# A change to a kernel

A Trainium2 kernel in raw Bass. Each change is traced through the code before it is run; then its result is given, and at the end why.

## The inputs

The reference program's inputs, by name, type and shape:

~~~text
L0_attn_x: float32 [8, 2048, 512]
L0_attn_log_A: float32 [512, 64]
L0_attn_B_param: float32 [512, 64]
L0_attn_C: float32 [512, 64]
L0_attn_D: float32 [512]
L0_ffn_ln_g: float32 [512]
L0_ffn_ln_b: float32 [512]
L0_ffn_w_qkv_l: float32 [512, 1536]
L0_ffn_w_out_l: float32 [512, 512]
L0_ffn_null_q: float32 [512]
L0_ffn_rt_q: float32 [1, 512]
L0_ffn_rt_kv: float32 [1, 512]
L0_ffn_rms_g: float32 [512]
L0_ffn_w_q_h: float32 [512, 512]
L0_ffn_w_kv_h: float32 [512, 8, 128]
L0_ffn_null_kv: float32 [2, 8, 64]
L0_ffn_w_out_h: float32 [512, 512]
~~~

## The kernel

This version passes the check below. Parts that the changes do not touch are left out, as marked.

~~~python
from contextlib import ExitStack
import numpy as np
import concourse.bass as bass
import concourse.mybir as mybir
F32 = mybir.dt.float32
I32 = mybir.dt.int32
U32 = mybir.dt.uint32
BF16 = mybir.dt.bfloat16
F32R = mybir.dt.float32r
ALU = mybir.AluOpType
ACT = mybir.ActivationFunctionType
AX_X = mybir.AxisListType.X
AX_XY = mybir.AxisListType.XY
P = 128
BATCH, SEQ, DIM, STATE = 8, 2048, 512, 64
HEADS, DH = 8, 64
HDH = HEADS * DH
QKV = 3 * HDH
WIN = 64
PAIRS = HEADS // 2
CHUNK = P
NCH = SEQ // CHUNK
TILES = BATCH * NCH
KC = DIM // P
# ... lines 25 to 27 left out
NQ, NKV = 512, 1024
# ... lines 29 to 35 left out
def open_tensors(nc, ctx, dtype=F32):
    def sb(name, shape, dt=dtype):
        return ctx.enter_context(nc.sbuf_tensor(name, shape, dt))
    def ps(name, shape, dt=dtype):
        return ctx.enter_context(nc.psum_tensor(name, shape, dt))
    def sem(name):
        return ctx.enter_context(nc.semaphore(name))
# ... lines 43 to 59 left out
def prepare_phase(nc, x, log_A, B_param, C, D, keep, kpad, first_group, cb_wide, new_sem, spent):
# ... lines 61 to 63 left out
    with ExitStack() as ctx:
        sb, ps, _ = open_tensors(nc, ctx)
# ... lines 66 to 72 left out
        raw = sb("raw", [P, 3, 2, P])
# ... lines 74 to 101 left out
        with nc.Block() as block:
            @block.sync
            def _(sp):
                for n, a in enumerate((log_A, B_param, C)):
                    rows = a.rearrange("(h p two) n -> p h (two n)", p=P, two=2)
# ... lines 107 to 119 left out
            def _(pool):
# ... lines 121 to 129 left out
            def _(pe):
# ... lines 131 to 146 left out
            def _(act):
# ... lines 148 to 165 left out
            def _(v):
# ... lines 167 to 210 left out
    step(nc.vector.scalar_tensor_tensor(out=mean[:, :], in0=sums[:, :, 1], scalar=float(rest), in1=sums[:, :, 0],
                                        op0=ALU.mult, op1=ALU.add))
# ... lines 213 to 216 left out
    step(nc.vector.scalar_tensor_tensor(out=tmp[:, :], in0=sums[:, :, 1], scalar=float(rest), in1=sums[:, :, 0],
                                        op0=ALU.mult, op1=ALU.add))
    step(nc.vector.tensor_reduce(tmp2[:, :], bn[:, :, :, 2::3], AX_XY, ALU.add))
    step(nc.vector.scalar_tensor_tensor(out=tmp[:, :], in0=tmp[:, :], scalar=P / 2, in1=tmp2[:, :],
                                        op0=ALU.mult, op1=ALU.add))
# ... lines 222 to 228 left out
def conv_homes(sb):
    cols = NCH * BATCH
# ... lines 231 to 244 left out
def conv_phase(nc, x, keep, kpad, x2, homes, xg, first_in, x2_out, load_weights, new_sem, spent):
# ... lines 246 to 248 left out
    with ExitStack() as ctx:
        sb, ps, _ = open_tensors(nc, ctx)
# ... lines 251 to 275 left out
        with nc.Block() as block:
            @block.sync
            def _(sp):
# ... lines 279 to 301 left out
            def _(v):
                HALF = SUB // 2
                def normalise(g, sub, it, par, h):
                    src = xg[g % 2][:, :, :, columns(sub * SUB + h * HALF, HALF)].rearrange("p c b d -> p b c d")
                    dst = xn[par][:, h * HALF:(h + 1) * HALF, :]
                    nc.vector.tensor_tensor(dst.rearrange("p d (b c) -> p b c d", c=NCH), src, spread(mean[:, :], [NCH, BATCH], [1, NCH], [0, HALF]),
                                            ALU.subtract).then_inc(norm_step, 1)
                    v.wait_ge(norm_step, it * 2 + h + 1)
                    nc.vector.tensor_tensor(dst, dst, by_column(rstd), ALU.mult).then_inc(normed, 1)
# ... lines 311 to 375 left out
            def _(act):
# ... lines 377 to 381 left out
                def keep_tails(it):
                    wait(act, states_summed, it * 2)
                    for h in range(2):
                        act.wait_ge(tails_turned, it * 2 + h + 1)
                        nc.scalar.activation(tail[:, 4 * h:4 * h + 4, :], ps_tail[:, 4 * h:4 * h + 4, :],
                                             ACT.Identity).then_inc(tails_made, 1)
# ... lines 388 to 392 left out
                def turn_toep(it):
                    act.wait_ge(toep_in, it * 16 + 16)
                    nc.scalar.activation(toep[it % 2][:, :, :], toep_back[:, :, ::-1], ACT.Identity).then_inc(toep_made, 1)
# ... lines 396 to 413 left out
            def _(pool):
# ... lines 415 to 429 left out
            def _(pe):
# ... lines 431 to 451 left out
                def make_y(it, par):
                    pe.wait_ge(toep_made, it + 1)
                    pe.wait_ge(scanned, it + 1)
                    for h in range(2):
# ... lines 456 to 462 left out
                        for i in range(4):
                            for f in pair:
                                q, mine = f % 2 * 4 + i, slice(f // 2 * STATE, (f // 2 + 1) * STATE)
# ... lines 466 to 481 left out
def light_weights_phase(nc, raws, raw_in, w, x2, last_group, x2_out, spent):
    with ExitStack() as ctx:
        sb, ps, sem = open_tensors(nc, ctx)
        g_col, b_col, null_row, raw_rt, raw, raw_o = raws
# ... lines 486 to 491 left out
        made, hi_made, dve = (sem(f"lw_{n}") for n in "made hi dve".split())
# ... lines 493 to 497 left out
        with nc.Block() as block:
            @block.gpsimd
            def _(pool):
# ... lines 501 to 503 left out
            def _(sp):
                for c in range(NCH):
                    store_chunk(sp, x2, last_group, x2_out, DIM // P - 1, c)
                for stored in x2_out:
                    sp.wait_ge(stored, 16 * NCH // 4 * (DIM // P))
            @block.tensor
            def _(pe):
# ... lines 511 to 522 left out
            def _(v):
                v.wait_ge(raw_in, RAWS_IN)
                nc.vector.tensor_scalar(g_q[:, :], g_col[:, :], DH ** -0.5, None, ALU.mult).then_inc(dve, 1)
# ... lines 526 to 540 left out
                nc.vector.tensor_tensor(w["out_lo"][:, :, :], raw_o[:, :, :], w["out_hi"][:, :, :].bitcast(F32),
                                        ALU.subtract).then_inc(dve, 1)
                nc.vector.tensor_reduce(rt_mean[:, :], raw_rt, AX_X, ALU.add).then_inc(dve, 1)
                v.wait_ge(dve, RT_SUM)
                nc.vector.tensor_scalar(rt_mean[:, :], rt_mean[:, :], 1.0 / DIM, None, ALU.mult).then_inc(dve, 1)
# ... lines 546 to 553 left out
            def _(act):
# ... lines 555 to 561 left out
                nc.scalar.activation(w["out_hi"][:, :, :], raw_o[:, :, :], ACT.Identity).then_inc(hi_made, 1)
ROUTES = 2
NULL_COLS = 72
ROWS = ROUTES * BATCH
QB, KVB = NQ // P, NKV // P
RING = 8
GT = 4
FIRST = 8
LOOK = 5
STAT_AT = ((0, 1), (2,), (3, 4), (5,))
SLOTS = 6
PER_SEQ = NCH // GT * SLOTS
BIG_BIT = 30
GROUP = GT * P
def product(nc, out, left, right, first=True, last=True):
    (lh, ll), (rh, rl) = left, right
    nc.tensor.matmul(out, lh, rh, start=first, stop=False)
    nc.tensor.matmul(out, lh, rl, start=False, stop=False)
    return nc.tensor.matmul(out, ll, rh, start=False, stop=last)
# ... lines 581 to 592 left out
def light_phase(nc, x2, out, w, keep, s_all, cut, ahead, tables):
# ... lines 594 to 596 left out
    with ExitStack() as ctx:
        sb, ps, sem = open_tensors(nc, ctx)
# ... lines 599 to 618 left out
        xt_hi = sb("l_xt_hi", [P, KC, RING * P], F32R)
        xt_lo = sb("l_xt_lo", [P, KC, RING * P], F32R)
# ... lines 621 to 634 left out
        ps_s = ps("l_ps_s", [P, 2, PAIRS, 2 * P])
# ... lines 636 to 665 left out
        SIDE, MAIN, BOTH = slice(0, WIN), slice(WIN, WIN + P), slice(0, WIN + P)
        def key_runs(j, win):
            at, end = j % RING * P, RING * P
# ... lines 669 to 706 left out
        def rounds(g, j, b):
            if not isinstance(g, int):
                first = j // 2 * 3 + j % 2 * 2
# ... lines 710 to 726 left out
        with nc.Block() as block:
            @block.sync
            def _(sp):
# ... lines 730 to 737 left out
                for slot in range(SLOTS):
                    sp.dma_start(ahead[:, slot, :], x2_t[FIRST + slot]).then_inc(ahead_in[slot], 16)
                sp.wait_ge(x_normed, 1)
                sp.dma_start(xin[:, 0, :], x2_t[2]).then_inc(x_in[0], 16)
                def body(g, j, live, b, routing=False):
# ... lines 743 to 757 left out
                    if not routing:
                        for slot, k in tiles_ahead(j, b):
# ... lines 760 to 762 left out
                            sp.dma_start(ahead[:, slot, :], x2_t[b * PER_SEQ + (FIRST + k + SLOTS)]).then_inc(ahead_in[slot], 16)
# ... lines 764 to 767 left out
            def _(pe):
# ... lines 769 to 776 left out
                def unit(bank, what, made):
                    kind, n, group = what
                    tokens = slice(group % 2 * GROUP, (group % 2 + 1) * GROUP)
                    for k in range(KC):
                        if kind == "v":
                            mine = slice(tokens.start + n * P, tokens.start + (n + 1) * P)
# ... lines 783 to 799 left out
                def scores(j):
                    t = (j - 7) % NCH
                    for pair in range(PAIRS):
                        for h, win in ((0, 0), (1, 1), (0, 1), (1, 0)):
                            rows = slice(h * DH, (h + 1) * DH)
# ... lines 805 to 818 left out
                def turn_side(j):
                    for n in range(HEADS):
                        side, cols = prob[j % 2][:, n // PAIRS, n % PAIRS, SIDE], slice(n * WIN, (n + 1) * WIN)
# ... lines 822 to 835 left out
                pe.wait_ge(zeroed, ZEROED)
# ... lines 837 to 875 left out
                    nc.tensor.matmul(ps_d[:, 0:COLS], tables["before"], tables["equal_c"], start=True, stop=True)
# ... lines 877 to 882 left out
                    nc.tensor.matmul(ps_d[:, 0:COLS], tables["before"], tables["chosen"], start=True, stop=True)
# ... lines 884 to 961 left out
            def _(act):
# ... lines 963 to 967 left out
                def keep_xt(g, j):
                    wait(act, xt_made, g + 1)
                    nc.scalar.activation(xt_hi[:, :, j % RING * P:(j % RING + 1) * P],
                                         ps_c[:, :].rearrange("p (k t) -> p k t", k=KC), ACT.Identity).then_inc(xt_hi_kept, 1)
# ... lines 972 to 974 left out
                def keep_unit(bank, what, kept):
                    if what[0] == "v":
                        nc.scalar.activation(unit_target(what), bank[:, :], ACT.Identity).then_inc(kept, 1)
# ... lines 978 to 980 left out
                act.wait_ge(zeroed, ZEROED)
# ... lines 982 to 1009 left out
                def body(g, j, live, b, routing=False):
# ... lines 1011 to 1029 left out
                    if live(9):
                        wait(act, o_made, g - 8)
                        nc.scalar.activation(at_hi[:, :, :].rearrange("p k t -> p (k t)"), ps_d[:, :],
                                             ACT.Identity).then_inc(o_hi_kept, 1)
                    if live(7):
                        exps(g, (j - 7) % NCH, 0)
                    if live(8):
                        wait(act, main1_made, g - 7)
                        nc.scalar.activation(pt_main[:, 1, :, :].rearrange("p a q -> p (a q)"), ps_a[:, :],
                                             ACT.Identity).then_inc(main1_kept, 1)
# ... lines 1040 to 1049 left out
            def _(v):
                nc.vector.memset(wall[:, :], -1e30).then_inc(zeroed, 1)
                nc.vector.memset(dots[:, :, :].rearrange("p r n -> p (r n)"), 0.0).then_inc(zeroed, 1)
                nc.vector.memset(pt_side[:, :, :, :].rearrange("p h a q -> p (h a q)"), 0.0).then_inc(zeroed, 1)
                nc.vector.memset(val_side[:, :, :].rearrange("p r n -> p (r n)"), 0.0).then_inc(zeroed, 1)
                v.wait_ge(zeroed, ZEROED)
                def keep_xt_lo(g, j):
                    mine = slice(j % RING * P, (j % RING + 1) * P)
                    wait(v, xt_hi_kept, g + 1)
                    nc.vector.tensor_tensor(xt_lo[:, :, mine], ps_c[:, :].rearrange("p (k t) -> p k t", k=KC),
                                            xt_hi[:, :, mine].bitcast(F32), ALU.subtract).then_inc(xt_kept, 1)
                def keep_unit(bank, what, kept):
                    if what[0] == "v":
                        nc.vector.tensor_copy(unit_target(what), bank[:, :]).then_inc(kept, 1)
# ... lines 1064 to 1074 left out
                def squares(first, n, halves, at):
                    step, mean = stat_chain(at), keep["mean2"][:, columns(first, n)]
                    dev, var, square = dev_var[:, 0, 0:n], dev_var[:, 1, 0:n], square_all[:, :, 0:n]
                    wait(v, bn_made, first + n)
# ... lines 1079 to 1117 left out
                def look_ahead(j, b, which):
                    for slot, k in tiles_ahead(j, b)[which:which + 1]:
                        wait(v, ahead_in[slot], b * (16 * NCH // GT) + 16 * (j // GT + 2))
                        nc.vector.bn_stats(bn[:, j // GT % 2, slot, :], ahead[:, slot, :]).then_inc(bn_made, 1)
                        routing_dots(ahead[:, slot, :], dots_before(j, b, k), [dots[:, r, k:k + 1] for r in range(ROUTES)])
                        if k == PER_SEQ - 1:
                            first = b * PER_SEQ + FIRST
# ... lines 1125 to 1131 left out
                def step(ins, at=None):
# ... lines 1133 to 1135 left out
                    v.wait_ge(r_step, r_steps if at is None else at + r_steps)
# ... lines 1137 to 1167 left out
                def between():
                    groups = LOOK * NCH // GT
                    first = TILES - SLOTS
# ... lines 1171 to 1306 left out
                def body(g, j, live, b, routing=False):
# ... lines 1308 to 1335 left out
                    if live(9):
                        wait(v, o_hi_kept, g - 8)
                        nc.vector.tensor_tensor(at_lo[:, :, :].rearrange("p k t -> p (k t)"), ps_d[:, :],
                                                at_hi[:, :, :].bitcast(F32).rearrange("p k t -> p (k t)"),
                                                ALU.subtract).then_inc(o_kept, 1)
# ... lines 1341 to 1370 left out
            def _(pool):
# ... lines 1372 to 1379 left out
                pool.wait_ge(zeroed, ZEROED)
                def body(g, j, live, b, routing=False):
# ... lines 1382 to 1389 left out
                    if live(7):
                        t = (j - 7) % NCH
                        wait(pool, inv_made, g - 6)
                        for h in range(2):
                            mine = prob[t % 2][:, h, :, :]
# ... lines 1395 to 1407 left out
                steps(pool, body, make_tables)
def heavy_weights(nc, ctx, rms_g, w_q, w_kv, null_kv, w_out, null_q, w):
    sb, _, sem = open_tensors(nc, ctx)
# ... lines 1411 to 1417 stand in the diff
        sem(f"hw_{n}") for n in ("loaded", "null_in", "zeroed", "g_q", "hi", "lo", "null_hi"))
    LOADS, NULLS = 3, 5
# ... lines 1420 to 1430 stand in the diff
        sp.dma_start(raw_q[:, :, :], w_q.rearrange("(k p) n -> p k n", p=P)).then_inc(loaded, 16)
        sp.dma_start(raw_kv[:, :, :, :, :].rearrange("p k h w d -> p k (h w d)"),
                     w_kv.rearrange("(k p) h n -> p k (h n)", p=P)).then_inc(loaded, 16)
        sp.dma_start(w["out"][:, :, :], w_out.rearrange("(k p) n -> p k n", p=P)).then_inc(null_in, 16)
        for half in range(2):
            sp.dma_start(raw_null[half * DH:(half + 1) * DH, :], null_kv[0].rearrange("h d -> d h"),
                         allow_slow_non_contiguous=True).then_inc(null_in, 16)
        for row, src in ((w["null_v"][:, :], null_kv[1]), (w["null_row"][:, :], null_q)):
# ... lines 1439 to 1451 stand in the diff
            nc.scalar.activation(g_q[:, :], g_col[:, :], ACT.Identity, scale=DH ** -0.5).then_inc(g_q_made, 1)
            act.wait_ge(g_q_made, 1)
        for hi, _, raw, scale in parts(k):
            last = nc.scalar.activation(hi, raw, ACT.Identity, scale=scale[:, k:k + 1])
# ... lines 1456 to 1464 stand in the diff
            last = nc.vector.scalar_tensor_tensor(out=lo, in0=raw, scalar=scale[:, k:k + 1], in1=hi.bitcast(F32),
                                                  op0=ALU.mult, op1=ALU.subtract)
        return last
    return on_sync, on_gpsimd, on_scalar, nulls_on_scalar, on_vector
def routing_phase(nc, tables, keep, lists, weights):
    HI = max(QB, KVB)
    with ExitStack() as ctx:
        sb, ps, sem = open_tensors(nc, ctx)
# ... lines 1473 to 1487 left out
        with nc.Block() as block:
            @block.sync
            def _(sp):
                load_weights(sp)
            @block.gpsimd
            def _(pool):
# ... lines 1494 to 1497 left out
            def _(pe):
# ... lines 1499 to 1508 left out
            def _(act):
                nc.scalar.activation(column_b[:, :], column, ACT.Identity).then_inc(wide_made, 1)
                nc.scalar.activation(steps_wide[:, :, :], spread(steps[:, 0:P], [1, P], [0, NCH]), ACT.Identity).then_inc(wide_made, 1)
                for row in range(ROWS):
# ... lines 1513 to 1515 left out
                    nc.scalar.activation(listed[:, row, :, :].rearrange("p w h -> p (w h)"),
                                         ps_list[row % 4][:, 0:PARTS * HI], ACT.Identity).then_inc(list_kept, 1)
                round_nulls(act)
            @block.vector
            def _(v):
# ... lines 1521 to 1547 left out
                for n, name in enumerate(("factor", "mean", "scale")):
# ... lines 1549 to 1554 left out
def heavy_phase(nc, x2, out, w, keep, lists, shared, val):
    out_rows = out.rearrange("b n d -> (b n) d")
    x2_rows = x2.rearrange("b n d -> (b n) d")
    GROUPS = 1 + NKV // (GT * P)
# ... lines 1559 to 1564 stand in the diff
    HALF = KT // 2
    with ExitStack() as ctx:
        sb, ps, sem = open_tensors(nc, ctx)
        rows_in = [sb(f"h_rows{i}", [P, DIM]) for i in range(SLOTS)]
        at_prob = nc.sbuf_base
        prob = [sb(f"h_prob{i}", [P, NKV]) for i in range(2)]
        at_probs_t = nc.sbuf_base
        probs_t = [sb(f"h_probs_t{i}", [P, KT, P]) for i in range(4)]
# ... lines 1573 to 1589 stand in the diff
        res = [sb("h_res", [P, DIM]), shared]
        ps_s = [ps(f"h_ps_s{i}", [P, 2, 512]) for i in range(2)]
        ps_t = [ps(f"h_ps_t{i}", [P, KT // 2, P]) for i in range(2)]
        ps_o = ps("h_ps_o", [P, KC * P])
        ps_x = ps("h_ps_x", [P, 512])
        gathered = [sem(f"h_gathered{i}") for i in range(SLOTS)]
        res_out = [sem(f"h_res_out{i}") for i in range(2)]
        doubled = [sem(f"h_doubled{a}") for a in range(PAIRS)]
        (normed, xt_turned, xt_hi_kept, xt_kept, projected, hi_kept, lo_kept, v_kept, null_made,
         null_rows_kept, null_rows_turned, null_kept, s_made, max_step, max_made, exp_made, pt_made, pt_kept_dve, pt_kept_act, attended, gap_made,
         null_exp_made, null_part_made, null_turned, null_t_kept, inv_step, inv_wide_made, inv_turned, o_read, att_kept, out_made, res_made) = (
             sem("h_" + n) for n in (
                 "normed xt_turned xt_hi_kept xt_kept projected hi_kept lo_kept v_kept null_made "
                 "null_rows_kept null_rows_turned null_kept s_made max_step max_made exp_made pt_made pt_kept_dve pt_kept_act attended gap_made "
# ... lines 1604 to 1610 left out
        def entry(name, b, n):
            at = b * KVB + n if n < QB else (b + BATCH) * KVB + n - QB
            flat = lists[name][:, :, :].rearrange("p r h -> p (r h)")
            return flat[:, columns(at, 1)]
        def bank(m):
            return ps_s[m % 4 // 2][:, m % 2, :]
        def rows_bank(n):
            at = bank(n) if n < GT else (ps_t[0], ps_t[1], ps_o, ps_x)[n % GT]
            return at if n < GT else at[:, :] if n % GT >= 2 else at[:, :, :].rearrange("p a k -> p (a k)")
        with nc.Block() as block:
            @block.sync
            def _(sp):
                with sp.Fori(0, BATCH) as b:
                    for a in range(PAIRS):
# ... lines 1625 to 1633 stand in the diff
                    out=out_rows, out_offset=bass.IndirectOffsetOnAxis(ap=entry("token", t // QB, t % QB), axis=0),
                    in_=res[t % 2][:, :], in_offset=None, compute_op=ALU.add).then_inc(res_out[t % 2], 16)
            @block.gpsimd
            def _(pool):
                def gather(n):
                    if n >= SLOTS:
                        pool.wait_ge(xt_turned, n - SLOTS + 1)
                    b, t = n // ROWT, n % ROWT
# ... lines 1642 to 1646 left out
                for b in range(BATCH):
                    for n in range(b * ROWT + SLOTS, min((b + 1) * ROWT + SLOTS, BATCH * ROWT)):
                        gather(n)
                    for qt in range(QB):
# ... lines 1651 to 1658 left out
                        nc.gpsimd.tensor_copy(inv_wide[:, :].rearrange("p (h d) -> p h d", h=HEADS),
                                              spread(inv[:, qt % 2, :], [1, HEADS], [0, DH])).then_inc(inv_wide_made, 1)
# ... lines 1661 to 1666 left out
            def _(pe):
                def turn_rows(b, n):
                    pe.wait_ge(normed, b * ROWT + n + 1)
# ... lines 1670 to 1675 left out
                    if n >= 2 * GT:
                        pe.wait_ge(xt_kept, b * ROWT + n - GT + 1)
                    if n == 2 * GT + 3:
                        pe.wait_ge(null_kept, b + 1)
                    for k in range(KC):
                        last = nc.tensor.transpose(rows_bank(n)[:, k * P:(k + 1) * P],
# ... lines 1682 to 1690 stand in the diff
                    for k in range(KC):
                        cols = slice(t * P, (t + 1) * P)
                        last = product(nc, bank(t), (xt_hi[g % 2][:, k, cols], xt_lo[g % 2][:, k, cols]),
# ... lines 1694 to 1705 stand in the diff
                    for qt in range(QB):
                        last = nc.tensor.transpose(ps_x[:, qt * HEADS:(qt + 1) * HEADS], null_rows[:, qt * P:(qt + 1) * P],
                                                   ident[0:HEADS, 0:HEADS])
                    last.then_inc(null_rows_turned, 1)
                def scores(b, i):
                    qt, h = i // HEADS, i % HEADS
                    if i < 2:
# ... lines 1713 to 1723 stand in the diff
                    for half in range(2):
                        if i >= 1:
                            pe.wait_ge((pt_kept_dve, pt_kept_act)[half], b * STEPS + i)
                        for n in range(KT // 2):
                            at = (half * (KT // 2) + n) * P
                            last = nc.tensor.transpose(ps_t[half][:, n, :], prob[i % 2][:, at:at + P], ident[:, :])
                        last.then_inc(pt_made, 1)
                def attend(b, pair, half):
                    qt, k = pair // PAIRS, pair % PAIRS
                    pe.wait_ge((pt_kept_dve, pt_kept_act)[half], b * STEPS + 2 * pair + 2)
                    if k == 0 and half == 0:
                        wait(pe, o_read, b * QB + qt)
                    for n in range(half * HALF, (half + 1) * HALF):
                        for odd in range(2):
                            h = 2 * k + odd
# ... lines 1739 to 1761 left out
                def sequence(b, before, after):
                    pe.wait_ge(xt_kept, b * ROWT + GT)
                    for a in range(PAIRS):
# ... lines 1765 to 1769 left out
                        project_t(b, 0, a, w["q_hi"], w["q_lo"], a)
                    for g in range(1, GROUPS):
                        pe.wait_ge(xt_kept, b * ROWT + (g + 1) * GT)
                        for a in range(PAIRS):
                            if g == 1:
                                pe.wait_ge(lo_kept, b * ROWT + a + 1)
                            else:
                                pe.wait_ge(v_kept, b * KT + (g - 2) * GT + a + 1)
                            project_t(b, g, g * 8 - 4 + a, w["k_hi"], w["k_lo"], a)
                        if g == 1:
                            null_scores(b)
                        for t in range(GT):
# ... lines 1782 to 1790 stand in the diff
                    scores(b, 1)
                    for i in range(STEPS + 2):
                        if i < STEPS:
                            turn_probs(b, i)
# ... lines 1795 to 1801 left out
                        if i >= 3 and i % 2 == 1:
                            for half in range(2):
                                attend(b, (i - 2) // 2, half)
# ... lines 1805 to 1813 left out
            def _(act):
                def keep_rows(b, n):
                    act.wait_ge(xt_turned, b * ROWT + n + 1)
# ... lines 1817 to 1819 left out
                        act.wait_ge(projected, b * 20 + 4)
                    nc.scalar.activation(xt_hi[n // GT % 2][:, :, n % GT * P:(n % GT + 1) * P],
                                         rows_bank(n).rearrange("p (k t) -> p k t", k=KC), ACT.Identity).then_inc(xt_hi_kept, 1)
                def keep_null(b, qt):
# ... lines 1824 to 1835 stand in the diff
                    if i >= 2:
                        act.wait_ge(pt_made, 2 * (b * STEPS + i) - 2)
                    nc.scalar.activation(prob[i % 2][:, :].rearrange("p (a k) -> p a k", a=2), ps_s[i % 2][:, :, :], ACT.Exp,
                                         bias=neg_max[:, qt % 2, h:h + 1],
                                         accum_out=total[:, qt % 2, h:h + 1]).then_inc(exp_made, 1)
                nc.scalar.preload_act_table_set("natural_log_exp_and_others")
                def sequence(b, before, after):
                    for a in range(PAIRS):
# ... lines 1844 to 1853 stand in the diff
                                    keep_rows(b, n)
                            if t == 3 and g + 1 == GROUPS:
                                exponential(b, 0)
                            act.wait_ge(projected, b * 20 + g * 8 + t + 1)
                            nc.scalar.activation(val[:, (g - 1) * GT + t, :], bank(t), ACT.Identity,
                                                 scale=entry("factor", b, g * GT + t)).then_inc(v_kept, 1)
                    for i in range(STEPS):
# ... lines 1861 to 1865 left out
                        nc.scalar.activation(probs_t[i % 4][:, HALF:, :], ps_t[1][:, :, :],
                                             ACT.Identity).then_inc(pt_kept_act, 1)
# ... lines 1868 to 1881 left out
            def _(v):
                def normalise(b, n):
                    slot = n % SLOTS
                    v.wait_ge(gathered[slot], (b * (ROWT // SLOTS) + n // SLOTS + 1) * 16)
                    nc.vector.tensor_scalar(rows_in[slot][:, :], rows_in[slot][:, :], entry("mean", b, n), entry("scale", b, n),
                                            ALU.subtract, ALU.mult).then_inc(normed, 1)
                def keep_rows_lo(b, n):
                    v.wait_ge(xt_hi_kept, b * ROWT + n + 1)
                    at = slice(n % GT * P, (n % GT + 1) * P)
                    nc.vector.tensor_tensor(xt_lo[n // GT % 2][:, :, at], rows_bank(n).rearrange("p (k t) -> p k t", k=KC),
# ... lines 1892 to 1908 stand in the diff
                    v.wait_ge(s_made, b * STEPS + i + 1)
                    nc.vector.tensor_reduce(at, ps_s[i % 2][:, :, :].rearrange("p a k -> p (a k)"), AX_X, ALU.max,
                                            negate=True).then_inc(max_step, 1)
                    v.wait_ge(max_step, b * STEPS + i + 1)
                    nc.vector.tensor_tensor(at, at, neg_null[:, qt, h:h + 1], ALU.min).then_inc(max_made, 1)
                def keep_result(b, qt):
                    v.wait_ge(out_made, b * QB + qt + 1)
                    wait(v, res_out[qt % 2], (b * (QB // 2) + qt // 2) * 16)
                    nc.vector.scalar_tensor_tensor(out=res[qt % 2][:, :], in0=ps_x[:, :], scalar=entry("factor", b, qt),
                                                   in1=w["null_row"][:, :], op0=ALU.mult, op1=ALU.subtract).then_inc(res_made, 1)
# ... lines 1919 to 1922 left out
                def divide(b, qt):
# ... lines 1924 to 1926 left out
                    nc.vector.tensor_tensor(att_t[:, :], ps_x[:, :], att_sum[:, :], ALU.mult).then_inc(att_kept, 1)
                def sequence(b, before, after):
# ... lines 1929 to 1932 left out
                    for a in range(PAIRS):
# ... lines 1934 to 1939 left out
                    for g in range(1, GROUPS):
                        for a in range(PAIRS):
                            keep_lo(b, g * 8 - 4 + a, g * GT + a)
                            if g + 1 < GROUPS:
# ... lines 1944 to 1950 stand in the diff
                            v.wait_ge(null_kept, b + 1)
                        if g + 1 < GROUPS:
                            for n in range((g + 1) * GT, (g + 2) * GT):
# ... lines 1954 to 1956 left out
                    for i in range(STEPS + 2):
# ... lines 1958 to 1972 left out
                        if i % HEADS == HEADS - 3 and i < STEPS:
                            v.wait_ge(max_made, b * STEPS + i + 3)
                            nc.vector.tensor_tensor(null_gap[:, qt % 2, :], neg_max[:, qt % 2, :], neg_null[:, qt, :],
                                                    ALU.subtract).then_inc(gap_made, 1)
# ... lines 1977 to 1994 left out
def ssm_then_routed_attention(nc, x, log_A, B_param, C, D, ln_g, ln_b, w_qkv, w_out, null_q, rt_q, rt_kv,
# ... lines 1996 to 1998 left out
    with ExitStack() as whole:
        sb, _, sem = open_tensors(nc, whole)
# ... lines 2001 to 2003 left out
        with ExitStack() as convolution:
            sb, _, new_sem = open_tensors(nc, convolution)
# ... lines 2006 to 2013 left out
            flat = first_group[:, :, :, :].rearrange("p c b d -> p (c b d)")
            sizes = (KC, KC, DIM, 2 * DIM, KC * QKV, KC * DIM)
            starts = [GROUP_LEN - sum(sizes[n:]) for n in range(len(sizes))]
            g_col, b_col, null_row, raw_rt, raw, raw_o = (flat[:, at:at + size] for at, size in zip(starts, sizes))
            raw_rt = raw_rt.rearrange("p (r n) -> p r n", r=ROUTES)
            raw, raw_o = (a.rearrange("p (k n) -> p k n", k=KC) for a in (raw, raw_o))
            raws = (g_col, b_col, null_row, raw_rt, raw, raw_o)
            def load_weights(sp):
# ... lines 2022 to 2026 left out
                for row, src in ((null_row, null_q), (raw_rt[:, 0], rt_q[0]), (raw_rt[:, 1], rt_kv[0])):
                    sp.dma_start(row, bass.AP(tensor=src.tensor, offset=src.offset,
                                              ap=[[0, P], [1, DIM]])).then_inc(raw_in, 16)
# ... lines 2030 to 2032 left out
        sb, _, _ = open_tensors(nc, whole)
# ... lines 2034 to 2036 left out
        carry = sb("ahead_then_values", [P, SLOTS + ROUTES, DIM])
        ahead, rt = carry[:, 0:SLOTS, :], carry[:, SLOTS:SLOTS + ROUTES, :]
        shared = sb("scores_then_results", [P, DIM])
# ... lines 2040 to 2042 left out
        with ExitStack() as light:
            sb, _, _ = open_tensors(nc, light)
            keep |= {n: sb(n, [P, TILES]) for n in ("rstd2", "shift2", "rstd23", "shift23")}
            w = {"rt": rt, "row": sb("w_row", [P, DIM])}
            w |= {n: sb(f"w_{n}", [P, PAIRS]) for n in ("bias_q", "bias_k")}
            w |= {n: sb(f"w_{n}", [P, KC, QKV], F32R) for n in ("qkv_hi", "qkv_lo")}
            w |= {n: sb(f"w_{n}", [P, KC, DIM], F32R) for n in ("out_hi", "out_lo")}
# ... lines 2050 to 2057 stand in the diff
_INS = ["L0_attn_x", "L0_attn_log_A", "L0_attn_B_param", "L0_attn_C", "L0_attn_D", "L0_ffn_ln_g", "L0_ffn_ln_b",
        "L0_ffn_w_qkv_l", "L0_ffn_w_out_l", "L0_ffn_null_q", "L0_ffn_rt_q", "L0_ffn_rt_kv", "L0_ffn_rms_g",
        "L0_ffn_w_q_h", "L0_ffn_w_kv_h", "L0_ffn_null_kv", "L0_ffn_w_out_h"]
_OUT = (BATCH, SEQ, DIM)
# ... lines 2062 to 2075 left out
~~~

## The check

Each version is built for the chip and then run in the instruction-level simulator with its race detector on. The run must end, and the outputs must be finite and agree with the reference within bounds. A version can fail by a data race, a semaphore race, a deadlock, NaN or inf, wrong values, a read of memory that it has not written, or a refusal by the build. The simulator fills memory that was never written with NaN and refuses most reads of bytes that still belong to an earlier tile.

## Change 1, to the kernel above

~~~diff
--- before.py
+++ after.py
@@ -1411,7 +1411,6 @@
     raw_q = sb("hw_raw_q", [P, KC, HDH])
     raw_kv = sb("hw_raw_kv", [P, KC, HEADS, 2, DH])
     raw_null = sb("hw_raw_null", [P, HEADS])
-    null_hi = sb("hw_null_hi", [P, HEADS], F32R)
     g_col = sb("hw_g", [P, KC])
     g_q = sb("hw_g_q", [P, KC])
     loaded, null_in, zeroed, g_q_made, hi_made, lo_made, null_hi_made = (
@@ -1420,11 +1419,15 @@
     def parts(k):
         return ((w["q_hi"][:, k, :], w["q_lo"][:, k, :], raw_q[:, k, :], g_q),
                 (by_head(w["k_hi"], k), by_head(w["k_lo"], k), raw_kv[:, k, :, 0, :], g_col),
-                (by_head(w["v_hi"], k), by_head(w["v_lo"], k), raw_kv[:, k, :, 1, :], g_col))
+                (by_head(w["v_hi"], k), by_head(w["v_lo"], k), raw_kv[:, k, :, 1, :], g_col),
+                (w["k_hi"][:, k, HDH:], w["k_lo"][:, k, HDH:], raw_kv[:, k, 0, 0, :], g_col))
     def by_head(a, k):
-        return a[:, k, :].rearrange("p (h d) -> p h d", h=HEADS)
-    def null_column(first, end):
-        return w["null_k"][first:end, :, :].rearrange("p h c -> p (h c)")[:, 0:(HEADS - 1) * (NULL_COLS + 1) + 1:NULL_COLS + 1]
+        return a[:, k, 0:HDH].rearrange("p (h d) -> p h d", h=HEADS)
+    def null_columns(a, half):
+        mine = slice(half * DH, half * DH + DH)
+        flat = a[mine, :, :].rearrange("p h c -> p (h c)")
+        step = NULL_COLS + 2
+        return flat[:, half:half + (PAIRS - 1) * step + 1:step], raw_null[mine, half::2]
     def on_sync(sp):
         sp.dma_start(g_col[:, :], rms_g.rearrange("(k p) -> p k", p=P),
                      allow_slow_non_contiguous=True).then_inc(loaded, 16)
@@ -1439,13 +1442,16 @@
             sp.dma_start(row, bass.AP(tensor=src.tensor, offset=src.offset,
                                       ap=[[0, P], [1, DIM]])).then_inc(null_in, 16)
     def on_gpsimd(pool):
-        nc.gpsimd.memset(w["null_k"][:, :, :].rearrange("p h c -> p (h c)").bitcast(F32), 0.0).then_inc(zeroed, 1)
+        for n in ("null_hi", "null_lo"):
+            nc.gpsimd.memset(w[n][:, :, :].rearrange("p h c -> p (h c)").bitcast(F32), 0.0).then_inc(zeroed, 1)
         pool.wait_ge(null_in, 16 * NULLS)
         pool.wait_ge(null_hi_made, 2)
-        pool.wait_ge(zeroed, 1)
-        nc.gpsimd.tensor_tensor(null_column(DH, P), raw_null[DH:P, :], null_hi[DH:P, :].bitcast(F32),
-                                ALU.subtract).then_inc(lo_made, 1)
-        pool.wait_ge(lo_made, 1)
+        pool.wait_ge(zeroed, 2)
+        for half in range(2):
+            lo, raw = null_columns(w["null_lo"], half)
+            hi, _ = null_columns(w["null_hi"], half)
+            nc.gpsimd.tensor_tensor(lo, raw, hi.bitcast(F32), ALU.subtract).then_inc(lo_made, 1)
+        pool.wait_ge(lo_made, 2)
     def on_scalar(act, k):
         if k == 0:
             act.wait_ge(loaded, 16 * LOADS)
@@ -1456,9 +1462,10 @@
         last.then_inc(hi_made, 1)
     def nulls_on_scalar(act):
         act.wait_ge(null_in, 16 * NULLS)
-        act.wait_ge(zeroed, 1)
-        nc.scalar.activation(null_column(0, DH), raw_null[0:DH, :], ACT.Identity).then_inc(null_hi_made, 1)
-        nc.scalar.activation(null_hi[DH:P, :], raw_null[DH:P, :], ACT.Identity).then_inc(null_hi_made, 1)
+        act.wait_ge(zeroed, 2)
+        for half in range(2):
+            hi, raw = null_columns(w["null_hi"], half)
+            nc.scalar.activation(hi, raw, ACT.Identity).then_inc(null_hi_made, 1)
     def on_vector(v, k):
         v.wait_ge(hi_made, k + 1)
         for hi, lo, raw, scale in parts(k):
@@ -1559,6 +1566,7 @@
     ROWT = GT * GROUPS
     KVG = GROUPS - 1
     KT = NKV // P
+    KEYS = GT * P
     SLOTS = 4
     STEPS = QB * HEADS
     LAST = BATCH * QB - 1
@@ -1573,17 +1581,18 @@
         rows_shape = [P, KC, GT * P]
         xt_hi = [sb("h_xt_hi0", rows_shape, F32R), nc.alloc_sbuf_tensor_at("h_xt_hi1", rows_shape, F32R, offset=at_prob)]
         xt_lo = [sb("h_xt_lo0", rows_shape, F32R), nc.alloc_sbuf_tensor_at("h_xt_lo1", rows_shape, F32R, offset=at_probs_t)]
-        q2_hi = sb("h_q2_hi", [P, HEADS, NQ], F32R)
-        q2_lo = sb("h_q2_lo", [P, HEADS, NQ], F32R)
-        k2 = sb("h_k2", [P, HEADS, NKV], F32R)
+        q_hi = sb("h_q_hi", [P, PAIRS, 2, NQ], F32R)
+        q_lo = sb("h_q_lo", [P, PAIRS, 2, NQ], F32R)
+        k_hi = sb("h_k_hi", [P, PAIRS, 2, KEYS], F32R)
+        k_lo = sb("h_k_lo", [P, PAIRS, 2, KEYS], F32R)
         neg_null = sb("h_neg_null", [P, QB, HEADS])
-        null_rows = sb("h_null_rows", [HEADS, NQ])
         neg_max = sb("h_neg_max", [P, 2, HEADS])
         total = sb("h_total", [P, 2, HEADS])
         null_gap = sb("h_null_gap", [P, 2, HEADS])
         null_exp = sb("h_null_exp", [P, 2, HEADS])
         inv = sb("h_inv", [P, 2, HEADS])
         att = sb("h_att", [P, HEADS, DH])
+        null_rows = att[0:HEADS, :, :].rearrange("p h d -> p (h d)")
         inv_wide = sb("h_inv_wide", [P, HDH])
         att_sum = sb("h_att_sum", [P, KC * P])
         att_t = sb("h_att_t", [P, KC * P])
@@ -1625,9 +1634,9 @@
                         sp.wait_ge(lo_kept, b * ROWT + a + 1)
                         for odd in range(2):
                             mine, other = slice(odd * DH, odd * DH + DH), slice(DH - odd * DH, P - odd * DH)
-                            for q2 in (q2_hi, q2_lo):
-                                sp.dma_start(q2[other, 2 * a + odd, :].bitcast(F32),
-                                             q2[mine, 2 * a + odd, :].bitcast(F32)).then_inc(doubled[a], 16)
+                            for q in (q_hi, q_lo):
+                                sp.dma_start(q[other, a, 1, :].bitcast(F32),
+                                             q[mine, a, 0, :].bitcast(F32)).then_inc(doubled[a], 16)
             def scatter(pool, t):
                 pool.wait_ge(res_made, t + 1)
                 nc.gpsimd.indirect_dma_start(
@@ -1682,9 +1691,9 @@
                                                    rows_in[n % SLOTS][:, k * P:(k + 1) * P], ident[:, :])
                     last.then_inc(xt_turned, 1)
                 def project_t(b, g, m, hi, lo, a):
+                    at = a * P + (DH if g == 2 else 0)
                     for k in range(KC):
-                        cols = slice(a * P, (a + 1) * P)
-                        last = product(nc, bank(m), (hi[:, k, cols], lo[:, k, cols]), (xt_hi[g % 2][:, k, :], xt_lo[g % 2][:, k, :]),
+                        last = product(nc, bank(m), (hi[:, k, at:at + P], lo[:, k, at:at + P]), (xt_hi[g % 2][:, k, :], xt_lo[g % 2][:, k, :]),
                                        k == 0, k == KC - 1)
                     last.then_inc(projected, 1)
                 def project_v(b, g, t):
@@ -1694,12 +1703,9 @@
                                        (w["v_hi"][:, k, :], w["v_lo"][:, k, :]), k == 0, k == KC - 1)
                     last.then_inc(projected, 1)
                 def null_scores(b):
-                    for h in range(HEADS):
-                        if h % 2 == 0:
-                            pe.wait_ge(doubled[h // 2], (b + 1) * 64)
-                        for q2 in (q2_hi, q2_lo):
-                            last = nc.tensor.matmul(ps_x[0:NULL_COLS, :], w["null_k"][:, h, :], q2[:, h, :],
-                                                    start=(h == 0 and q2 is q2_hi), stop=(h == HEADS - 1 and q2 is q2_lo))
+                    for a in range(PAIRS):
+                        last = product(nc, ps_x[0:NULL_COLS, :], (w["null_hi"][:, a, :], w["null_lo"][:, a, :]),
+                                       (q_hi[:, a, 0, :], q_lo[:, a, 0, :]), a == 0, a == PAIRS - 1)
                     last.then_inc(null_made, 1)
                 def turn_null_rows(b):
                     pe.wait_ge(null_rows_kept, b + 1)
@@ -1713,11 +1719,15 @@
                         pe.wait_ge(v_kept, b * KT + KT - 2 + 2 * i)
                     if i >= 2:
                         pe.wait_ge(exp_made, b * STEPS + i - 1)
-                    for half in range(2):
-                        cols, rows = slice(half * 512, half * 512 + 512), slice(qt * P, (qt + 1) * P)
-                        nc.tensor.matmul(ps_s[i % 2][:, half, :], q2_hi[:, h, rows], k2[:, h, cols], start=True, stop=False)
-                        last = nc.tensor.matmul(ps_s[i % 2][:, half, :], q2_lo[:, h, rows], k2[:, h, cols],
-                                                start=False, stop=True)
+                    a, odd, queries = h // 2, h % 2, slice(qt * P, (qt + 1) * P)
+                    if qt == 0:
+                        pe.wait_ge(doubled[a], (b + 1) * 64)
+                    for n, (q, k) in enumerate(((q_hi, k_hi), (q_hi, k_lo), (q_lo, k_hi))):
+                        for half in range(2):
+                            rows = slice((odd ^ half) * DH, (odd ^ half) * DH + DH)
+                            slot = (h - half) // 2 % PAIRS
+                            last = nc.tensor.matmul(ps_s[i % 2][:, half, :], q[rows, a, half, queries], k[rows, slot, half, :],
+                                                    start=(n == 0), stop=(n == 2))
                     last.then_inc(s_made, 1)
                 def turn_probs(b, i):
                     pe.wait_ge(exp_made, b * STEPS + i + 1)
@@ -1782,9 +1792,9 @@
                             if t == 2 and g + 1 < GROUPS:
                                 for n in range((g + 1) * GT, (g + 2) * GT):
                                     turn_rows(b, n)
+                            pe.wait_ge(lo_kept, b * ROWT + g * GT + t + 1)
                             if t == 3 and g + 1 == GROUPS:
                                 scores(b, 0)
-                            pe.wait_ge(lo_kept, b * ROWT + g * GT + t + 1)
                             project_v(b, g, t)
                             if t == 0 and g == 1:
                                 turn_null_rows(b)
@@ -1824,12 +1834,9 @@
                     act.wait_ge(null_turned, b * QB + qt + 1)
                     wait(act, att_kept, b * QB + qt)
                     nc.scalar.activation(att_sum[:, :], ps_x[:, :], ACT.Identity).then_inc(null_t_kept, 1)
-                def keep_hi(b, m, dst, cols, n):
+                def keep_hi(b, m, dst):
                     act.wait_ge(projected, b * 20 + m + 1)
-                    for odd in range(2):
-                        mine = slice(odd * DH, odd * DH + DH)
-                        last = nc.scalar.activation(dst[mine, 2 * (m % 4) + odd, cols], bank(m)[mine, :], ACT.Identity)
-                    last.then_inc(hi_kept, 1)
+                    nc.scalar.activation(dst, bank(m), ACT.Identity).then_inc(hi_kept, 1)
                 def exponential(b, i):
                     qt, h = i // HEADS, i % HEADS
                     act.wait_ge(max_made, b * STEPS + i + 1)
@@ -1844,10 +1851,10 @@
                         if a == 3:
                             for n in range(GT, 2 * GT):
                                 keep_rows(b, n)
-                        keep_hi(b, a, q2_hi, slice(0, NQ), a)
+                        keep_hi(b, a, q_hi[:, a, 0, :])
                     for g in range(1, GROUPS):
                         for a in range(PAIRS):
-                            keep_hi(b, g * 8 - 4 + a, k2, slice((g - 1) * GT * P, g * GT * P), a)
+                            keep_hi(b, g * 8 - 4 + a, k_hi[:, a, g - 1, :])
                         for t in range(GT):
                             if t == 2 and g + 1 < GROUPS:
                                 for n in range((g + 1) * GT, (g + 2) * GT):
@@ -1892,17 +1899,9 @@
                                             xt_hi[n // GT % 2][:, :, at].bitcast(F32), ALU.subtract).then_inc(xt_kept, 1)
                 def keep_lo(b, m, n):
                     v.wait_ge(hi_kept, b * ROWT + n + 1)
-                    for odd in range(2):
-                        mine, other = slice(odd * DH, odd * DH + DH), slice(DH - odd * DH, P - odd * DH)
-                        h = 2 * (m % 4) + odd
-                        if n < GT:
-                            last = nc.vector.tensor_tensor(q2_lo[mine, h, :], bank(m)[mine, :],
-                                                           q2_hi[mine, h, :].bitcast(F32), ALU.subtract)
-                        else:
-                            cols = slice((n // GT - 1) * GT * P, n // GT * GT * P)
-                            last = nc.vector.tensor_tensor(k2[other, h, cols], bank(m)[mine, :],
-                                                           k2[mine, h, cols].bitcast(F32), ALU.subtract)
-                    last.then_inc(lo_kept, 1)
+                    g, a = n // GT, n % GT
+                    hi, lo = (q_hi[:, a, 0, :], q_lo[:, a, 0, :]) if g == 0 else (k_hi[:, a, g - 1, :], k_lo[:, a, g - 1, :])
+                    nc.vector.tensor_tensor(lo, bank(m), hi.bitcast(F32), ALU.subtract).then_inc(lo_kept, 1)
                 def maximum(b, i):
                     qt, h = i // HEADS, i % HEADS
                     at = neg_max[:, qt % 2, h:h + 1]
@@ -1944,7 +1943,7 @@
                                 normalise(b, (g + 1) * GT + a)
                         if g == 1:
                             v.wait_ge(null_made, b + 1)
-                            nc.vector.tensor_copy(null_rows[:, :], ps_x[0:HEADS, :]).then_inc(null_rows_kept, 1)
+                            nc.vector.tensor_copy(null_rows, ps_x[0:HEADS, :]).then_inc(null_rows_kept, 1)
                             v.wait_ge(null_rows_turned, b + 1)
                             nc.vector.tensor_scalar(neg_null[:, :, :].rearrange("p q h -> p (q h)"), ps_x[:, 0:STEPS], -1.0, None,
                                                     ALU.mult).then_inc(null_kept, 1)
@@ -2050,8 +2049,10 @@
             light_weights_phase(nc, raws, raw_in, w, x2, last_group, x2_out, spent)
             light_phase(nc, x2, out, w, keep, s_all, cut, ahead, place)
         sb, _, _ = open_tensors(nc, whole)
-        w = {n: sb(f"w_{n}", [P, KC, HDH], F32R) for n in ("q_hi", "q_lo", "k_hi", "k_lo", "v_hi", "v_lo")}
-        w |= {"out": sb("w_out_h", [P, KC, DIM]), "null_k": sb("w_null_k", [P, HEADS, NULL_COLS], F32R)}
+        w = {n: sb(f"w_{n}", [P, KC, HDH], F32R) for n in ("q_hi", "q_lo", "v_hi", "v_lo")}
+        w |= {n: sb(f"w_{n}", [P, KC, HDH + DH], F32R) for n in ("k_hi", "k_lo")}
+        w |= {"out": sb("w_out_h", [P, KC, DIM]), "null_hi": sb("w_null_hi", [P, PAIRS, NULL_COLS], F32R),
+              "null_lo": sb("w_null_lo", [P, PAIRS, NULL_COLS], F32R)}
         w |= {n: sb(f"w_{n}", [P, DIM]) for n in ("null_v", "null_row")}
         routing_phase(nc, place, keep, lists, (rms_g, w_q_h, w_kv_h, null_kv, w_out_h, null_q, w))
         heavy_phase(nc, x2, out, w, keep, lists, shared, carry)
~~~

### Trace

1. The hunks in order.
- Weights: `null_hi` scratch goes. `parts` gains a fourth entry, `k_hi[:, k, HDH:]` from head 0. `null_columns` replaces `null_column`. Pool zeroes two tensors, and counts on `zeroed` and `lo_made` become 2. ACT writes two strided `null_hi` parts.
- Heavy constants and buffers: `KEYS`; `q_hi`, `q_lo`, `k_hi`, `k_lo` as `[P, PAIRS, 2, 512]` replace `q2_*` and `k2`; `null_rows` becomes a view of `att`.
- SP: the doubling DMAs go from `q[mine, a, 0]` to `q[other, a, 1]`.
- PE: `project_t` shifts its weight columns for g = 2. `null_scores` becomes four products without `doubled` waits. `scores` issues six 64-row matmuls and waits on `doubled` at qt = 0. The `lo_kept` wait moves before `scores(b, 0)`.
- ACT and DVE: `keep_hi` and `keep_lo` each become one whole-bank instruction; the null copy target changes.
- Outer weights: `k_*` widen to 576 columns; `null_hi` and `null_lo` replace `null_k`.

2. Null columns. `flat[:, half:half + (PAIRS - 1) * step + 1:step]` has step 74. Pair a, half h lands at 74a + h = 72a + (2a + h), which is column 2a + h of pair a. The last is 3*74 + 1 = 223, inside 288. The source `raw_null[mine, half::2]` yields heads 2a + half on that half's rows, four elements, and the two `raw_null` loads fill both halves. Head 2a + half therefore produces row 2a + half of `ps_x`, as before.

3. Are those bytes initialised and ordered? Pool's two memsets bring `zeroed` to 2, and both ACT and Pool wait for 2. ACT's two writes bring `null_hi_made` to 2; Pool waits for that before subtracting, then waits `lo_made` for 2. `null_in` reaches 16*5: out, two raw halves, two rows. All operands are SBUF, legal for Pool, and the bitcast subtraction has the old form. Closed.

4. The wrapped weight. `w["k_hi"][:, k, HDH:]` is 64 wide and `raw_kv[:, k, 0, 0, :]` is head 0's keys, 64 wide, with scale `g_col`. `on_vector` walks the same `parts`, so `k_lo` gets its tail too. The increment still sits on the last instruction of each k, and the ACT queue is strict FIFO. The widest read is a = 3, g = 2: 384 + 64 + 128 = 576, exactly the allocation.

5. Do `scores` pair the right heads? For g = 1, slot a holds head 2a on rows 0-63 and 2a+1 on rows 64-127. For g = 2, slot a holds 2a+1 below and 2a+2 above, with head 0 above in slot 3.
- h = 0: half 0 takes rows 0-63, slot 0, head 0. Half 1 takes rows 64-127, slot (-1)//2 % 4 = 3, head 0.
- h = 3: half 0 takes rows 64-127, slot 1, head 3. Half 1 takes rows 0-63, slot 1, head 3.
- h = 6: half 1 takes rows 64-127, slot 2, head 6.
- h = 7: half 1 takes rows 0-63, slot 3, head 7.
Query half 0 is `q[rows, a, 0]` with the head's own rows; half 1 reads the opposite rows of plane 1, which the DMA filled from that head. The contraction matches. The three passes are hi·hi, hi·lo and lo·hi, so no significant term is lost.

6. PSUM rules for the interleaved groups. Half 0 writes one bank of `ps_s[i % 2]`, half 1 the other, each started at n = 0 and stopped at n = 2. The Trainium skill's PSUM page makes a start clear only its own bank, so the groups do not disturb each other. Concurrent row tiles are dangerous in one bank; here a head's two row tiles use two banks, and i + 2 has the same parity, hence the same tile per bank. Project matmuls in those banks are followed by evacuation waits (`v_kept`) before scores 0 and 1.

7. Does `scores(b, 0)` read `k_lo` slot 3 too early? It is written by `keep_lo(b, 15, 11)`, the 12th `lo_kept` increment of the batch. At g = 2, t = 3 the moved wait asks for b*12 + 8 + 3 + 1 = b*12 + 12, now before the scores. That covers every k slot. Could the earlier wait deadlock? The increment needs `hi_kept` and the projection of m = 15, the latter issued before on PE, and both are independent of the scores. No cycle.

8. `null_scores` reads plane 0 only. Before it, the g = 1 loop waits `lo_kept` up to b*12 + 4, and DVE reached each after `hi_kept`, so all q slots are visible. Dropping `doubled` there is covered by `scores` at qt = 0, h 0 to 7, waiting each `doubled[a]` for (b+1)*64. Four DMAs per pair give 64.

9. Could batch b+1 overwrite q or k while still read? ACT's `keep_hi` waits `projected`, whose matmul follows the old scores on PE; MATMULs complete in program order by the Trainium skill's TensorE page. PE also waited for the old doubling DMAs before those scores. The new DMAs wait for new `lo_kept`, later than both. `doubled` increments of b+1 likewise follow PE's waits for b.

10. `null_rows` inside `att`. The view is eight partitions by 512 contiguous floats. DVE writes it after `null_made`, PE turns it, and DVE waits `null_rows_turned`. Could the null part of this batch overwrite it early? It needs `null_exp`, which needs `gap_made`, issued by DVE after that wait. Could the previous batch's `att` still be in use? Its producer and reader lines are left out; the printed `keep_null` shows the result arriving in `ps_x`, so on PE that turn has to precede `null_scores`, which reuses `ps_x`. The printed lines show no conflict.

11. Operand shapes: `k_hi[:, a, g - 1, :]` and `bank(m)` are both `[P, 512]`. Key half order is g - 1, agreeing with `val[(g - 1) * GT + t]`. Each DMA moves 64 partitions by 512 with disjoint source and destination.

12. Space in heavy. Old q2 and k2: 16384*2 + 32768 = 65536. New: four of 16384 = 65536. `null_rows` frees 2048; `k_*` weights grow 2*1024 = 2048; null weights 2304 before and 2*1152 = 2304 now. The net is 0 bytes, so the tight phase keeps its total. Routing grows 2048 less 32, and lacks the large heavy buffers.

13. No fault was found. The riskiest new access is the read of `k_hi`/`k_lo` slot 3 by `scores(b, 0)`, closed by the moved `pe.wait_ge(lo_kept, b * ROWT + g * GT + t + 1)`. The residual doubt is the `att` alias, whose other users are unprinted. The forecast is a pass.

Verdict before the run: it passes the check (chance of passing: 86 in 100).

### Result

The version passed the check. It also gave the right result on a Trainium2 chip.

## Why change 1 passed

A near version failed with a data race:

~~~text
RaceCondition: Single-core race (core 0)
READ(h_k_lo) without proper synchronization with prior op WRITE(h_k_lo) which is DVE instruction #3726, but this READ is only synchronized with DVE instructions through #3725.
Prior Instruction I-35557 : DVE TensorTensor wait:S[h_hi_kept]>=12 out=[dt.float32r@h_k_lo_set+3584:[[4096, 128], [1, 512]]] in=[dt.float32@h_ps_s1_set+512:[[1024, 128], [1, 512]], dt.float32@h_k_hi_set+3584:[[4096, 128], [1, 512]]] op=AluOpType.subtract  update:S[h_lo_kept]++1
[cut]
~~~

From that version to this one:

~~~diff
--- before.py
+++ after.py
@@ -1793,7 +1793,7 @@
                                 for n in range((g + 1) * GT, (g + 2) * GT):
                                     turn_rows(b, n)
+                            pe.wait_ge(lo_kept, b * ROWT + g * GT + t + 1)
                             if t == 3 and g + 1 == GROUPS:
                                 scores(b, 0)
-                            pe.wait_ge(lo_kept, b * ROWT + g * GT + t + 1)
                             project_v(b, g, t)
                             if t == 0 and g == 1:
~~~

The weakest point is the earliest read of the last key residual. `keep_lo(b, g * 8 - 4 + a, g * GT + a)` at g = 2, a = 3 writes `k_lo[:, 3, 1, :]` and makes the twelfth `lo_kept` of the sequence. `scores(b, 0)` reads the upper rows of that piece: for h = 0, half = 1 the slot is `(h - half) // 2 % PAIRS` = 3, because head 0's second half of keys sits in the wrapped upper rows of slot 3. The head issued first therefore needs the pair projected last.

At t = 3, g = 2, `pe.wait_ge(lo_kept, b * ROWT + g * GT + t + 1)` asks for 12b + 12 and now stands before the scores. In the near version it stood after them, so the last value PE had waited for was 12b + 11, from t = 2. The message agrees: the write at `h_k_lo_set+3584` is 3*1024 + 512, it waited for `h_hi_kept` >= 12, and the read was ordered only through DVE #3725 while the write is #3726. That the reader is the h = 0 matmul is likely; the message as shown names no read instruction.

The rule is the message's: a read must be synchronized with the prior write. `v_kept` does not supply it: the value that `scores(b, 0)` waits for goes back to `project_v` at g = 2, t = 1, before which PE had waited for `lo_kept` only up to 12b + 10.

The trace in hindsight. Step 7 decided it: the twelfth `lo_kept`, slot 3 and the threshold b*12 + 12 all recount correctly, and the near version's message names that write. The heads in step 5, the 64 per `doubled` semaphore in step 8 and the net 0 bytes in step 12 also recount. Step 9 partly rests on left-out lines of the PE loop, because the old scores must precede the next projections. Step 10 rests on the unprinted users of `att` and says so. The passing run and the right chip result leave no sign of trouble at either place; the result does not show which line protects `att`.

To carry over. When an operand is repacked so that an early consumer reads a wrapped or shifted slot, recompute which producer increment fills that slot and check that the consumer's wait reaches that count before the read, not after it.
